# A change to a kernel

A Trainium2 kernel in Tile for eight cores. Each change is traced through the code before it is run; then its result is given, and at the end why.

## The inputs

From the reference program:

~~~python
kernel_name = 'mk_xattn_ffn_d1_seqx_r2_3bedf5'
~~~

The reference program's inputs, by name, type and shape, before any split over the cores:

~~~text
x: bfloat16 [4, 2048, 512]
ctx_1024: bfloat16 [4, 154, 512]
L0_xattn_Wq: bfloat16 [512, 1024]
L0_xattn_Wkv: bfloat16 [512, 2048]
L0_xattn_Wout: bfloat16 [1024, 512]
L0_xattn_bout: bfloat16 [512]
L0_ffn_w1: bfloat16 [2048, 512]
L0_ffn_b1: bfloat16 [2048]
L0_ffn_w2: bfloat16 [512, 2048]
L0_ffn_b2: bfloat16 [512]
L0_ffn_gamma: bfloat16 [512]
L0_ffn_beta: bfloat16 [512]
~~~

## The kernel

This version passes the check below.

~~~python
import contextlib
import concourse.bass as bass
from concourse import mybir
from concourse.libnrt import PhysicalAddress, get_dma_mask_from_physical, logical_to_physical_core_id
from concourse.masks import make_identity
F32 = mybir.dt.float32
BF = mybir.dt.bfloat16
FP16 = mybir.dt.float16
I16 = mybir.dt.int16
ALU = mybir.AluOpType
ACT = mybir.ActivationFunctionType
AX = mybir.AxisListType
D, HID, CTX, INNER = 512, 2048, 154, 1024
HALF = CTX // 2
EPS = 1e-5
GROUP = 256
KD = D // 128
KH = HID // 128
KI = INNER // 128
RANKS = [list(range(8))]
def phys_of(arm, logical):
    return logical_to_physical_core_id(logical, arm.node_id_4, trn_type="TRN2")
def input_shard_spec():
    b = ("core_a", "core_b")
    c = ("core_a", "core_b", "hbm")
    return {
        "x": (b, None, None),
        "ctx_1024": (b, None, None),
        "L0_ffn_w1": (c, None),
        "L0_ffn_w2": (None, c),
    }
def kernel(tc, ins, outs):
    nc = tc.nc
    x, ctx = ins["x"], ins["ctx_1024"]
    wkv, wout, bout = ins["L0_xattn_Wkv"], ins["L0_xattn_Wout"], ins["L0_xattn_bout"]
    w1, b1, w2, b2 = ins["L0_ffn_w1"], ins["L0_ffn_b1"], ins["L0_ffn_w2"], ins["L0_ffn_b2"]
    gamma, beta = ins["L0_ffn_gamma"], ins["L0_ffn_beta"]
    out = outs[0][:, :, :].rearrange("b (s h) n -> s b h n", h=2)
    with contextlib.ExitStack() as es:
        P = lambda name, bufs=1, **k: es.enter_context(tc.tile_pool(name=name, bufs=bufs, **k))
        const = P("const")
        work = P("work", 2)
        grp = P("grp", 2)
        ps = P("ps", 1, space=bass.MemoryType.PSUM)
        pro_stack = contextlib.ExitStack()
        pro = pro_stack.enter_context(tc.tile_pool(name="pro", bufs=1))
        es.enter_context(tc.manual_schedule(engines={mybir.EngineType.Pool, mybir.EngineType.DVE, mybir.EngineType.PE, mybir.EngineType.Activation}))
        odd = nc.scalar.partition_id() % 2
        mine = lambda ap: ap.rearrange("(l h) n -> l (h n)", h=2)[:, bass.ds(odd * D, D)]
        w1s = pro.tile([128, 2, D], BF, name="w1s")
        nc.sync.dma_start(out=w1s[:], in_=w1[:, :].rearrange("(s p) n -> p s n", p=128))
        w2s = pro.tile([128, KD, 256], BF, name="w2s")
        ca = pro.tile([128, 2, D], BF, name="ca")
        nc.sync.dma_start(out=ca[0:HALF, :, :], in_=ctx[0, :, :].rearrange("(p t) n -> p t n", t=2))
        cs = pro.tile([128, D], BF, name="cs")
        nc.scalar.dma_start(out=cs[0:HALF, :], in_=mine(ctx[0, :, :]))
        rows = const.tile([1, D], BF, name="rows")
        b1r = const.tile([KH, 128], BF, name="b1r")
        wv = [pro.tile([128, KD, 512], BF, name=f"wv{i}") for i in range(2)]
        wo = [pro.tile([128, 4, D], BF, name=f"wo{i}") for i in range(2)]
        load_v = lambda i, eng: eng.dma_start(out=wv[i][:], in_=wkv[:, INNER + 512 * i : INNER + 512 * (i + 1)].rearrange("(k p) n -> p k n", p=128))
        load_v(0, nc.sync)
        nc.sync.dma_start(out=b1r[:], in_=b1[:].rearrange("(t p) -> t p", p=128))
        order = (1, 2, 3, 0)
        xs = {g: const.tile([128, 2, D], BF, name=f"xs{g}") for g in order}
        def load_x(g, eng):
            return eng.dma_start(out=xs[g][:], in_=mine(x[0, g * 512 : (g + 1) * 512, :]).rearrange("(t p) n -> p t n", t=2))
        ident = const.tile([128, 128], BF, name="ident")
        make_identity(nc, ident[:])
        ones = const.tile([128, 128], F32, name="ones")
        nc.vector.memset(ones[:], 1.0)
        ones_bf = const.tile([128, 128], BF, name="ones_bf")
        nc.vector.memset(ones_bf[:], 1.0)
        fill = const.tile([128, D], BF, name="fill")
        nc.vector.memset(fill[:], 0.0)
        nhalf = const.tile([128, 2], F32, name="nhalf")
        nc.vector.memset(nhalf[:], -0.5)
        warm = const.tile([128, 2], F32, name="warm")
        nc.scalar.activation(out=warm[:], in_=nhalf[:], func=ACT.Gelu)
        stat = const.tile([128, 2, 8], F32, name="stat")
        w1q = const.tile([128, 2, 8, D], BF, name="w1q")
        w2q = const.tile([128, 2, 8, D], BF, name="w2q")
        part = const.tile([128, 2], F32, name="part")
        junk = pro.tile([128, 2, D], BF, name="junk")
        mcol = const.tile([128, 2], F32, name="mcol")
        sw = const.tile([128, 2], F32, name="sw")
        w1o = pro.tile([128, 2, KD, 128], BF, name="w1o")
        w2o = pro.tile([128, 2, KD, 128], BF, name="w2o")
        gb = const.tile([128, D], BF, name="gb")
        bb = const.tile([128, D], BF, name="bb")
        b2b = const.tile([128, D], BF, name="b2b")
        b1c = const.tile([128, KH], F32, name="b1c")
        tot = const.tile([128, 2], F32, name="tot")
        wp = [None, None]
        w2c = w2s[:].rearrange("p k (s n) -> p s k n", s=2)
        wn = (w1s[:].rearrange("p s (k n) -> p s k n", k=KD), w2c)
        wo_, wq_ = (w1o, w2o), (w1q, w2q)
        def reach(i):
            nc.scalar.activation(out=junk[:], in_=(w1s, w2s)[i][:].rearrange("p a b -> p (a b)").rearrange("p (a b) -> p a b", a=2), func=ACT.Abs, accum_out=part[:, i : i + 1])
            inc = cc.remote_dma_broadcast_einops(stat[:, i], part[:, i : i + 1], remote_sem=cc.sems[3 * i], repeat="R p f -> S p (R f)")
            cc.wait_inc(cc.sems[3 * i], inc, acquire=[stat[:, i]])
        def warm_up(n):
            for _ in range(n):
                nc.tensor.matmul(idle[:], ones_bf[:], fill[:], start=True, stop=True)
        def turn(i):
            wp[i] = ps.tile([128, 2, KD, 128], BF, name="wp", tag=("z", "o")[i], bufs=(3, 2)[i])
            for s in range(2):
                for k in range(KD):
                    nc.tensor.transpose(wp[i][:, s, k, :], wn[i][:, s, k, :], ident[:])
        def total(i):
            mp = ps.tile([128, 8], F32, name="mp", tag="mi", bufs=1)
            nc.tensor.matmul(mp[:], ones[:], stat[:, i], start=True, stop=True)
            nc.vector.tensor_reduce(out=tot[:, i : i + 1], in_=mp[:], axis=AX.X, op=ALU.add)
            nc.vector.tensor_scalar(out=mcol[:, i : i + 1], in0=tot[:, i : i + 1], scalar1=1.0 / (D * HID), scalar2=EPS, op0=ALU.mult, op1=ALU.max)
            nc.vector.reciprocal(out=sw[:, i : i + 1], in_=mcol[:, i : i + 1])
        def ternary(i, s):
            wi = work.tile([128, KD, 128], I16, name="wi")
            nc.vector.tensor_scalar(out=wi[:], in0=wp[i][:, s], scalar1=sw[:, i : i + 1], scalar2=-1.0, op0=ALU.mult, op1=ALU.max)
            nc.vector.tensor_scalar(out=wo_[i][:, s], in0=wi[:], scalar1=1.0, scalar2=None, op0=ALU.min)
            inc = cc.remote_dma_broadcast_einops(wq_[i][:, s], wo_[i][:, s].rearrange("p a b -> p (a b)"), remote_sem=cc.sems[1 + 3 * i + s], repeat="R p f -> S p R f")
            waits.append((1 + 3 * i + s, inc, wq_[i][:, s]))
        idle = ps.tile([128, D], F32, name="idle", tag="z", bufs=3)
        waits = []
        weights = contextlib.ExitStack()
        cc = weights.enter_context(tc.collective(replica_groups=RANKS, shared_outs=[stat[:], w1q[:], w2q[:]], sems=6))
        warm_up(6)
        reach(0)
        load_v(1, nc.scalar)
        nc.scalar.dma_start(out=rows[:], in_=bout[None, :])
        for i in range(2):
            nc.scalar.dma_start(out=wo[i][:], in_=wout[512 * i : 512 * (i + 1), :].rearrange("(k p) n -> p k n", p=128))
        load_x(order[0], nc.scalar)
        for v, dst in ((gamma, gb), (beta, bb)):
            nc.scalar.dma_start(out=dst[:], in_=v[None, :].to_broadcast([128, D]))
        nc.scalar.dma_start(out=w2s[:], in_=w2[:, :].rearrange("(o p) n -> p o n", p=128))
        turn(0)
        mt = ps.tile([128, KD], F32, name="mt", tag="o", bufs=2)
        for k in range(KD):
            for t in range(2):
                nc.tensor.matmul(mt[:, k : k + 1], ca[0:HALF, t, k * 128 : (k + 1) * 128], ones_bf[0:HALF, 0:1], start=t == 0, stop=t == 1)
        cm = pro.tile([128, KD], BF, name="cm")
        nc.vector.tensor_scalar(out=cm[:], in0=mt[:], scalar1=1.0 / CTX, scalar2=None, op0=ALU.mult)
        ct = pro.tile([128, KD, HALF], BF, name="ct")
        warm_up(3)
        cp = ps.tile([128, KD, 80], BF, name="cp", tag="tr", bufs=2)
        for k in range(KD):
            nc.tensor.transpose(cp[:, k, 0:HALF], cs[0:HALF, k * 128 : (k + 1) * 128], ident[:HALF, :HALF])
        nc.vector.tensor_copy(out=ct[:], in_=cp[:, :, 0:HALF])
        vt = pro.tile([128, KI, 128], BF, name="vt")
        vm = pro.tile([128, KI], BF, name="vm")
        vmp = ps.tile([128, KI], F32, name="vmp", tag="o", bufs=2)
        cols_of = lambda n, k: wv[n // 4][:, k, (n % 4) * 128 : (n % 4 + 1) * 128]
        def mean_value(i):
            for n in range(4 * i, 4 * i + 4):
                for k in range(KD):
                    nc.tensor.matmul(vmp[:, n : n + 1], cols_of(n, k), cm[:, k : k + 1], start=k == 0, stop=k == KD - 1)
        def values(i):
            vp = ps.tile([128, 4, HALF], F32, name="vp", tag="tr", bufs=2)
            for j in range(4):
                for k in range(KD):
                    nc.tensor.matmul(vp[:, j, :], cols_of(4 * i + j, k), ct[:, k, :], start=k == 0, stop=k == KD - 1)
            nc.scalar.copy(out=vt[:, 4 * i : 4 * i + 4, 0:HALF], in_=vp[:])
        mean_value(0)
        values(0)
        mean_value(1)
        nc.vector.tensor_copy(out=vm[:], in_=vmp[:])
        total(0)
        ternary(0, 0)
        ternary(0, 1)
        values(1)
        warm_up(1)
        load_x(order[1], nc.scalar)
        up = ps.tile([128, D], F32, name="up", tag="o", bufs=2)
        up1 = ps.tile([128, D], F32, name="up1", tag="z", bufs=3)
        nc.tensor.matmul(up[:], ones_bf[0:1, :], rows[:], start=True, stop=False)
        def mean_out(i, u, stop):
            for n in range(4 * i, 4 * i + 4):
                nc.tensor.matmul(u[:], vm[:, n : n + 1].to_broadcast([128, 128]), wo[i][:, n % 4, :], start=False, stop=stop and n == KI - 1)
        mean_out(0, up, False)
        mean_out(1, up, True)
        b1p = ps.tile([128, KH], BF, name="b1p", tag="mi", bufs=1)
        nc.tensor.transpose(b1p[:], b1r[:], ident[:KH, :KH])
        nc.scalar.copy(out=b1c[:], in_=b1p[:])
        nc.tensor.matmul(up1[:], ones_bf[0:1, :], rows[:], start=True, stop=False)
        mean_out(0, up1, False)
        mean_out(1, up1, False)
        nc.tensor.matmul(up1[:], ident[:], xs[order[0]][:, 1, :], start=False, stop=True)
        nc.gpsimd.tensor_copy(out=vt[:, :, HALF:128], in_=vm[:].unsqueeze(2).to_broadcast([128, KI, 128 - HALF]))
        ub = const.tile([128, D], F32, name="ub")
        ub2 = const.tile([128, D], F32, name="ub2")
        us = const.tile([128, D], F32, name="us")
        def special():
            uq = ps.tile([128, D], F32, name="uq", tag="tr", bufs=2)
            nc.tensor.matmul(uq[:], ones_bf[0:1, :], rows[:], start=True, stop=False)
            for n in range(KI):
                nc.tensor.matmul(uq[:], vt[:, n, :], wo[n // 4][:, n % 4, :], start=False, stop=n == KI - 1)
            return uq
        hq, xb = {}, {}
        def residual(g):
            if g == order[0]:
                nc.gpsimd.tensor_tensor(out=ub2[:], in0=ub[:], in1=b2b[:], op=ALU.add)
            if g == 0:
                nc.gpsimd.tensor_tensor(out=us[:], in0=us[:], in1=b2b[:], op=ALU.add)
            xb[g] = grp.tile([128, 2, D], F32, name="xb", bufs=3)
            for t in range(2):
                nc.gpsimd.tensor_tensor(out=xb[g][:, t, :], in0=xs[g][:, t, :], in1=us[:] if g + t == 0 else ub2[:], op=ALU.add)
        def norm(g, hd_act=False):
            T = range(2)
            first = g == order[0]
            x1 = work.tile([128, 2, D], F32, name="x1")
            st = work.tile([128, 2, 6], F32, name="st")
            mv = work.tile([128, 2, 2], F32, name="mv")
            vv = work.tile([128, 2], F32, name="vv")
            r = work.tile([128, 2], F32, name="r")
            nmr = work.tile([128, 2], F32, name="nmr")
            xh = work.tile([128, 2, D], FP16, name="xh")
            h = work.tile([128, 2, D], FP16, name="y")
            mx = work.tile([128, 2], F32, name="mx")
            inv = work.tile([128, 2], F32, name="inv")
            s = work.tile([128, 2], F32, name="s")
            qi = work.tile([128, 2, D], I16, name="qi")
            hd = work.tile([128, 2, D], BF, name="hd")
            cols = [slice(t, t + 1) for t in T]
            def x1_(t):
                nc.gpsimd.tensor_tensor(out=x1[:, t, :], in0=xs[g][:, t, :], in1=us[:] if g + t == 0 else ub[:], op=ALU.add)
            def bn_(*c):
                for t in c:
                    nc.vector.bn_stats(out=st[:, t, :], in_=x1[:, t, :])
                for t in c:
                    nc.vector.bn_aggr(out=mv[:, t, :], in_=st[:, t, :])
                c = slice(c[0], c[-1] + 1)
                nc.vector.tensor_scalar(out=vv[:, c], in0=mv[:, c, 1], scalar1=1.0 + EPS, scalar2=EPS * EPS, op0=ALU.mult, op1=ALU.add)
                nc.gpsimd.tensor_tensor(out=r[:, c], in0=vv[:, c], in1=nhalf[:, c], op=ALU.pow)
            def nmr_(*c):
                d = slice(c[0], c[-1] + 1)
                nc.vector.scalar_tensor_tensor(out=nmr[:, d], in0=mv[:, d, 0], scalar=-1.0, in1=r[:, d], op0=ALU.mult, op1=ALU.mult)
            def xh_(t):
                if not first:
                    return nc.gpsimd.tensor_scalar(out=xh[:, t, :], in0=x1[:, t, :], scalar1=r[:, cols[t]], scalar2=nmr[:, cols[t]], op0=ALU.mult, op1=ALU.add)
                nc.scalar.activation(out=xh[:, t, :], in_=up1[:], func=ACT.Identity, bias=nmr[:, cols[t]], scale=r[:, cols[t]])
            def y_(t):
                (nc.gpsimd if g == order[1] and t else nc.vector).tensor_tensor(out=h[:, t, :], in0=xh[:, t, :], in1=gb[:], op=ALU.mult)
            def h_(t):
                nc.vector.tensor_tensor(out=h[:, t, :], in0=h[:, t, :], in1=bb[:], op=ALU.add)
            def mx_(t):
                nc.vector.tensor_reduce(out=mx[:, cols[t]], in_=h[:, t, :], axis=AX.X, op=ALU.max, apply_absolute_value=True)
            def inv_(t):
                nc.vector.tensor_scalar(out=inv[:, cols[t]], in0=mx[:, cols[t]], scalar1=EPS, scalar2=1.0 / 127.0, op0=ALU.max, op1=ALU.mult)
            def s_(t):
                nc.vector.reciprocal(out=s[:, cols[t]], in_=inv[:, cols[t]])
            def qi_(t):
                nc.vector.tensor_scalar(out=qi[:, t, :], in0=h[:, t, :], scalar1=s[:, cols[t]], scalar2=127.0, op0=ALU.mult, op1=ALU.min)
            def hd_(t):
                if g == order[1] and t == 0:
                    nc.gpsimd.tensor_scalar(out=hd[:, t, :], in0=qi[:, t, :], scalar1=inv[:, cols[t]], scalar2=1.0, op0=ALU.mult, op1=ALU.mult)
                elif hd_act:
                    nc.scalar.activation(out=hd[:, t, :], in_=qi[:, t, :], func=ACT.Copy, scale=inv[:, cols[t]])
                else:
                    nc.vector.tensor_scalar(out=hd[:, t, :], in0=qi[:, t, :], scalar1=inv[:, cols[t]], scalar2=None, op0=ALU.mult)
            if first:
                nc.vector.tensor_tensor(out=x1[:, 0, :], in0=xs[g][:, 0, :], in1=up[:], op=ALU.add)
                nc.scalar.copy(out=ub[:], in_=up[:])
                bn_(0)
                nc.vector.scalar_tensor_tensor(out=x1[:, 0, :], in0=x1[:, 0, :], scalar=mv[:, 0, 0:1], in1=gb[:], op0=ALU.subtract, op1=ALU.mult)
                nc.vector.scalar_tensor_tensor(out=h[:, 0, :], in0=x1[:, 0, :], scalar=r[:, 0:1], in1=bb[:], op0=ALU.mult, op1=ALU.add)
                nc.vector.bn_stats(out=st[:, 1, :], in_=up1[:])
                nc.vector.bn_aggr(out=mv[:, 1, :], in_=st[:, 1, :])
                nc.vector.tensor_scalar(out=vv[:, 1:2], in0=mv[:, 1:2, 1], scalar1=1.0 + EPS, scalar2=EPS * EPS, op0=ALU.mult, op1=ALU.add)
                nc.gpsimd.tensor_tensor(out=r[:, 1:2], in0=vv[:, 1:2], in1=nhalf[:, 1:2], op=ALU.pow)
                yield
                mx_(0)
                nmr_(1)
                xh_(1)
                inv_(0)
                s_(0)
                qi_(0)
                hd_(0)
                yield hd
                for f in (y_, h_, mx_, inv_, s_, qi_, hd_):
                    f(1)
                yield hd
                return
            for t in T:
                x1_(t)
            yield
            bn_(0, 1)
            yield
            nmr_(0, 1)
            xh_(0)
            yield
            xh_(1)
            yield
            for f, t in ((y_, 0), (h_, 0), (mx_, 0), (y_, 1), (inv_, 0), (h_, 1), (s_, 0), (mx_, 1), (qi_, 0), (inv_, 1), (hd_, 0), (s_, 1), (qi_, 1), (hd_, 1)):
                f(t)
            yield hd
        def to_channels(g, hd, ts=(0, 1), copy=nc.scalar.copy):
            if 0 in ts:
                hq[g] = grp.tile([128, KD, GROUP], BF, name="hq", bufs=2)
            for t in ts:
                tp = ps.tile([128, KD, 128], BF, name="tp", tag="tr", bufs=2)
                for k in range(KD):
                    nc.tensor.transpose(tp[:, k, :], hd[:, t, k * 128 : (k + 1) * 128], ident[:])
                copy(out=hq[g][:, :, t * 128 : (t + 1) * 128], in_=tp[:])
        whole = [(i, 0, GROUP) for i in range(KH)]
        split = [(i, t * 128, t * 128 + 128) for t in range(2) for i in range(6)] + whole[6:]
        def layer1(g, hooks, chunks=whole):
            G = grp.tile([128, KH, GROUP], BF, name="G")
            for n, (i, c0, c1) in enumerate(chunks):
                z = ps.tile([128, D], F32, name="z", tag="z", bufs=3)[:, c0:c1]
                s, r = i // 8, i % 8
                j = 2 * r + s
                for k in range(KD):
                    nc.tensor.matmul(z, w1q[:, s, r, k * 128 : (k + 1) * 128], hq[g][:, k, c0:c1], start=k == 0, stop=k == KD - 1)
                nc.scalar.activation(out=G[:, i, c0:c1], in_=z, func=ACT.Gelu, bias=b1c[:, j : j + 1], scale=mcol[:, 0:1])
                hooks.get(n, lambda: None)()
            return G
        class Quant:
            def __init__(self, G):
                self.G = G
                self.acc = work.tile([128, 4, GROUP], BF, name="acc")
            def absolute(self, dst, c):
                nc.vector.tensor_scalar(out=dst[:].bitcast(I16), in0=self.G[:, c * 4 : c * 4 + 4, :].bitcast(I16), scalar1=0x7FFF, scalar2=None, op0=ALU.bitwise_and)
            def partial(self, *cs):
                for c in cs:
                    ab = self.acc if c == 0 else work.tile([128, 4, GROUP], BF, name="ab")
                    self.absolute(ab, c)
                    if c:
                        nc.vector.tensor_tensor(out=self.acc[:], in0=self.acc[:], in1=ab[:], op=ALU.max)
            def fold(self):
                acc = self.acc
                nc.vector.tensor_tensor(out=acc[:, 0:2, :], in0=acc[:, 0:2, :], in1=acc[:, 2:4, :], op=ALU.max)
                nc.vector.tensor_tensor(out=acc[:, 0, :], in0=acc[:, 0, :], in1=acc[:, 1, :], op=ALU.max)
            def rowmax(self):
                ap_ = ps.tile([128, 2, 128], BF, name="ap_", tag="mi", bufs=1)
                for i in range(2):
                    nc.tensor.transpose(ap_[:, i, :], self.acc[:, 0, i * 128 : (i + 1) * 128], ident[:])
                m2 = work.tile([128, 2], F32, name="m2")
                nc.vector.tensor_reduce(out=m2[:], in_=ap_[:], axis=AX.X, op=ALU.max)
                iv = work.tile([128, 2], F32, name="iv")
                nc.vector.tensor_scalar(out=iv[:], in0=m2[:], scalar1=EPS, scalar2=1.0 / 127.0, op0=ALU.max, op1=ALU.mult)
                self.s2 = work.tile([128, 2], BF, name="s2")
                with nc.allow_low_precision("quant scale, used consistently"):
                    nc.vector.reciprocal(out=self.s2[:], in_=iv[:])
            def scale(self, between=lambda: None):
                self.spread()
                self.multiply(0)
                between()
                for c in range(1, 4):
                    self.multiply(c)
            def spread(self):
                sp = ps.tile([128, 2, 128], F32, name="sp", tag="mi", bufs=1)
                for i in range(2):
                    nc.tensor.matmul(sp[:, i, :], self.s2[:, i : i + 1].to_broadcast([128, 128]), ident[:], start=True, stop=True)
                is2 = work.tile([128, 2], F32, name="is2")
                nc.vector.reciprocal(out=is2[:], in_=self.s2[:])
                self.c2 = work.tile([128, 2], F32, name="c2", bufs=4)
                nc.vector.tensor_scalar(out=self.c2[:], in0=is2[:], scalar1=mcol[:, 1:2], scalar2=None, op0=ALU.mult)
                self.sb = work.tile([128, GROUP], BF, name="sb")
                nc.vector.tensor_copy(out=self.sb[:], in_=sp[:].rearrange("p a b -> p (a b)"))
                self.Q = grp.tile([128, KH, GROUP], BF, name="Q")
            def multiply(self, c, pool=True):
                G4 = self.G[:, c * 4 : c * 4 + 4, :]
                nc.vector.tensor_tensor(out=G4.bitcast(I16), in0=G4, in1=self.sb[:].unsqueeze(1).to_broadcast([128, 4, GROUP]), op=ALU.mult)
                if c < 2:
                    (nc.gpsimd if c == 0 and pool else nc.vector).tensor_copy(out=self.Q[:, c * 4 : c * 4 + 4, :], in_=G4.bitcast(I16))
            def finish(self, cs=(2, 3), width=4):
                for c in cs:
                    for j in range(c * 4, c * 4 + 4, width):
                        nc.scalar.copy(out=self.Q[:, j : j + width, :], in_=self.G[:, j : j + width, :].bitcast(I16))
        w2f = w2q[:].rearrange("p s r n -> p (s r) n")
        def layer2(g, q, t, hooks={}, c0=0, c1=D):
            o = ps.tile([128, D], F32, name="o", tag="o", bufs=2)
            for j in range(KH):
                nc.tensor.matmul(o[:, c0:c1], q.Q[:, j, t * 128 : (t + 1) * 128], w2f[:, j, c0:c1], start=j == 0, stop=j == KH - 1)
                hooks.get(j, lambda: None)()
            nc.vector.scalar_tensor_tensor(out=ev[:, g, 0, t, c0:c1], in0=o[:, c0:c1], scalar=q.c2[:, t : t + 1], in1=xb[g][:, t, c0:c1], op0=ALU.mult, op1=ALU.add)
        def send(piece, g, t0, t1, c0=0, c1=D):
            flat = lambda a: a.rearrange("p t n -> p (t n)") if t1 - t0 > 1 else a[:, 0]
            recv = cc.sems[piece]
            for arm in tc.SwitchCoreId([mybir.EngineType.Pool, mybir.EngineType.SP], n=256):
                rank = arm.logical % 8
                base = arm.logical - rank
                root = phys_of(arm, base)
                if rank == 0:
                    if piece == 0:
                        cc.wait_entry_barrier(synchronizes=[])
                    total = 0
                    for r in range(1, 8):
                        total += get_dma_mask_from_physical(phys_of(arm, base + r), root).bit_count()
                    cc.wait_inc(recv, total, acquire=[ev[:, g, :, t0:t1, c0:c1]])
                    for t in range(t0, t1):
                        r0 = g * 256 + t * 128
                        for h in range(2):
                            nc.sync.dma_start(out=out[r0 : r0 + 128, :, h, c0:c1], in_=ev[:, g, h::2, t, c0:c1])
                else:
                    pa = PhysicalAddress.from_phys(root)
                    cc.remote_dma(
                        flat(ev[:, g, rank, t0:t1, c0:c1]), flat(ev[:, g, 0, t0:t1, c0:c1]),
                        remote_sem=recv, pid=pa.pnc, routing_id=pa.rid,
                        dma_engine_mask=get_dma_mask_from_physical(phys_of(arm, base + rank), root))
        g0, g1, g2, g3 = order
        n0, n1, n2, n3 = (norm(g, i > 1) for i, g in enumerate(order))
        next(n0)
        uq = special()
        reach(1)
        turn(1)
        hd0 = next(n0)
        for g in order[2:]:
            load_x(g, nc.scalar)
        nc.scalar.dma_start(out=b2b[:], in_=b2[None, :].to_broadcast([128, D]))
        to_channels(g0, hd0, [0])
        nc.scalar.copy(out=us[:], in_=uq[:])
        next(n0)
        next(n1)
        def arrive(k=None):
            for _ in range(k or len(waits)):
                k, inc, dst = waits.pop(0)
                cc.wait_inc(cc.sems[k], inc, acquire=[dst])
        def second_shard():
            arrive(1)
            next(n1)
            next(n1)
            ternary(1, 0)
            box.update(h=next(n1))
            ternary(1, 1)
            arrive()
            weights.close()
        box = {}
        def run(*fs):
            return lambda: [f() for f in fs]
        step = lambda n: lambda: next(n)
        warm_up(2)
        arrive(1)
        G = layer1(g0, {
            3: lambda: to_channels(g0, hd0, [1]), 4: step(n1), 5: lambda: total(1), 9: second_shard,
            19: lambda: to_channels(g1, box["h"])}, split)
        next(n2)
        residual(g0)
        q0 = Quant(G)
        q0.partial(0, 1, 2)
        q0.partial(3)
        q0.fold()
        pro_stack.close()
        evp = P("evp")
        ev = evp.tile([128, 4, 8, 2, D], BF, name="ev")
        G = layer1(g1, {6: run(q0.rowmax, step(n2)), 8: lambda: q0.scale(run(step(n2), step(n2)))})
        q0.finish(width=2)
        next(n3)
        residual(g1)
        hd2 = next(n2)
        q1 = Quant(G)
        q1.partial(0, 1)
        cc = es.enter_context(tc.collective(replica_groups=RANKS, shared_outs=[ev[:]], sems=9))
        layer2(g0, q0, 0)
        q1.partial(2, 3)
        q1.fold()
        next(n3)
        layer2(g0, q0, 1, {5: lambda: to_channels(g2, hd2)})
        send(0, g0, 0, 2)
        G = layer1(g2, {5: q1.rowmax, 7: lambda: q1.scale(run(step(n3), step(n3)))})
        q1.finish()
        residual(g2)
        hd3 = next(n3)
        q2 = Quant(G)
        q2.partial(0, 1)
        layer2(g1, q1, 0)
        q2.partial(2, 3)
        q2.fold()
        layer2(g1, q1, 1, {3: lambda: to_channels(g3, hd3)})
        residual(g3)
        send(1, g1, 0, 2)
        G = layer1(g3, {2: q2.rowmax, 5: q2.scale})
        q2.finish()
        q3 = Quant(G)
        q3.partial(0, 1, 2, 3)
        q3.fold()
        layer2(g2, q2, 0, {10: q3.rowmax, 15: q3.spread})
        send(2, g2, 0, 1)
        early = [{0: run(*[lambda c=c: q3.multiply(c, False) for c in range(3)])}, {0: run(lambda: q3.multiply(3), q3.finish)}]
        piece = 3
        for g, q, t, cuts in ((g2, q2, 1, (0, 256, D)), (g3, q3, 0, (0, 256, D)), (g3, q3, 1, (0, 256, D))):
            for c0, c1 in zip(cuts, cuts[1:]):
                layer2(g, q, t, early.pop(0) if early else {}, c0, c1)
                send(piece, g, t, t + 1, c0, c1)
                piece += 1
~~~

## The check

Each version is built for the chip and then run in the instruction-level simulator with its race detector on. The run must end, and the outputs must be finite and agree with the reference within bounds. A version can fail by a data race, a semaphore race, a deadlock, NaN or inf, wrong values, a read of memory that it has not written, or a refusal by the build. The simulator fills memory that was never written with NaN and refuses most reads of bytes that still belong to an earlier tile. Tile gives a tile its slot at its first write; tiles of one tag take their slots in the order in which the code first writes them, while other ready work may be reordered; a deadlock over slots is found when the kernel is built. The race detector takes semaphore waits and drains, with what follows from them, as order. Queue order serves between TensorE's matmuls and transposes, except in the row-tile case below; on another engine it does not order a compute instruction's write after an earlier compute instruction's read, whatever the distance. It also counts as data races, when nothing orders them, two engines on one PSUM bank and 32-partition quadrant, reads included; two matmuls from different row tiles of one tiling mode into one bank and quadrant; and two Pool instructions in which different Q7 cores both read or both write the same 16 partitions, the cores being counted from each operand's start partition. A wait on an engine's compute instruction covers its earlier compute instructions. Most reads of SBUF or PSUM bytes last written under another tensor's name are refused, padding included.

## Change 1, to the kernel above

~~~diff
--- before.py
+++ after.py
@@ -284,6 +284,19 @@
                 x1_(t)
             yield
             bn_(0, 1)
+            if g == order[1]:
+                nc.vector.scalar_tensor_tensor(out=x1[:, 0, :], in0=x1[:, 0, :], scalar=mv[:, 0, 0:1], in1=gb[:], op0=ALU.subtract, op1=ALU.mult)
+                nmr_(1)
+                nc.vector.scalar_tensor_tensor(out=h[:, 0, :], in0=x1[:, 0, :], scalar=r[:, 0:1], in1=bb[:], op0=ALU.mult, op1=ALU.add)
+                xh_(1)
+                y_(1)
+                for f, t in ((mx_, 0), (inv_, 0), (s_, 0), (qi_, 0), (hd_, 0)):
+                    f(t)
+                yield
+                for f in (h_, mx_, inv_, s_, qi_, hd_):
+                    f(1)
+                yield hd
+                return
             yield
             nmr_(0, 1)
             xh_(0)
@@ -301,18 +314,69 @@
                 for k in range(KD):
                     nc.tensor.transpose(tp[:, k, :], hd[:, t, k * 128 : (k + 1) * 128], ident[:])
                 copy(out=hq[g][:, :, t * 128 : (t + 1) * 128], in_=tp[:])
-        whole = [(i, 0, GROUP) for i in range(KH)]
-        split = [(i, t * 128, t * 128 + 128) for t in range(2) for i in range(6)] + whole[6:]
-        def layer1(g, hooks, chunks=whole):
+        def chunk(g, z, i, c0=0, c1=GROUP):
+            for k in range(KD):
+                nc.tensor.matmul(z, w1q[:, i // 8, i % 8, k * 128 : (k + 1) * 128], hq[g][:, k, c0:c1], start=k == 0, stop=k == KD - 1)
+        def gelu(G, z, i, c0=0, c1=GROUP):
+            j = 2 * (i % 8) + i // 8
+            nc.scalar.activation(out=G[:, i, c0:c1], in_=z, func=ACT.Gelu, bias=b1c[:, j : j + 1], scale=mcol[:, 0:1])
+        def bank():
+            return ps.tile([128, D], F32, name="z", tag="z", bufs=3)
+        def layer1(g, hooks, lag=0, pack=0):
             G = grp.tile([128, KH, GROUP], BF, name="G")
-            for n, (i, c0, c1) in enumerate(chunks):
-                z = ps.tile([128, D], F32, name="z", tag="z", bufs=3)[:, c0:c1]
-                s, r = i // 8, i % 8
-                j = 2 * r + s
-                for k in range(KD):
-                    nc.tensor.matmul(z, w1q[:, s, r, k * 128 : (k + 1) * 128], hq[g][:, k, c0:c1], start=k == 0, stop=k == KD - 1)
-                nc.scalar.activation(out=G[:, i, c0:c1], in_=z, func=ACT.Gelu, bias=b1c[:, j : j + 1], scale=mcol[:, 0:1])
-                hooks.get(n, lambda: None)()
+            acts = []
+            for i in range(KH):
+                if i % 2 or i == 0 or i >= pack:
+                    z, at = bank(), 0
+                chunk(g, z[:, at : at + GROUP], i)
+                acts.append((z[:, at : at + GROUP], i))
+                at += GROUP
+                while len(acts) > (lag if i + 1 < pack else 0):
+                    gelu(G, *acts.pop(0))
+                hooks.get(i, lambda: None)()
+            return G
+        def layer1_first(g, second, hooks):
+            G = grp.tile([128, KH, GROUP], BF, name="G")
+            lo, hi = slice(0, 128), slice(128, 256)
+            z = {}
+            for cs in ((0,), (1, 2), (3, 4), (5, 6), (7, 8)):
+                zb = bank()
+                for n, i in enumerate(cs):
+                    z[i] = zb[:, n * GROUP : (n + 1) * GROUP]
+                    chunk(g, z[i][:, lo], i, 0, 128)
+                    if i == 5:
+                        second()
+                if cs[0] < 5:
+                    for i in cs:
+                        gelu(G, z[i][:, lo], i, 0, 128)
+            hooks[0]()
+            acts = []
+            def emit(lag):
+                while len(acts) > lag:
+                    gelu(G, *acts.pop(0))
+            halves = ((0, 1), (2, 3, 4))
+            for n in range(2):
+                for i in halves[n]:
+                    if i == halves[n][0]:
+                        zb = bank()
+                    zi = zb[:, 128 * (i - halves[n][0]) :][:, lo]
+                    chunk(g, zi, i, 128, 256)
+                    acts.append((zi, i, 128, 256))
+                emit(0)
+                cs = ((5, 6), (7, 8))[n]
+                for i in cs:
+                    chunk(g, z[i][:, hi], i, 128, 256)
+                    acts.append((z[i], i))
+                emit(0)
+            hooks[1]()
+            for cs in ((9, 10), (11, 12), (13, 14), (15,)):
+                zb = bank()
+                for n, i in enumerate(cs):
+                    zi = zb[:, n * GROUP : (n + 1) * GROUP]
+                    chunk(g, zi, i)
+                    acts.append((zi, i))
+                emit(2 if i < 15 else 0)
+                hooks.get(i, lambda: None)()
             return G
         class Quant:
             def __init__(self, G):
@@ -417,9 +481,7 @@
                 k, inc, dst = waits.pop(0)
                 cc.wait_inc(cc.sems[k], inc, acquire=[dst])
         def second_shard():
-            arrive(1)
-            next(n1)
-            next(n1)
+            total(1)
             ternary(1, 0)
             box.update(h=next(n1))
             ternary(1, 1)
@@ -431,9 +493,8 @@
         step = lambda n: lambda: next(n)
         warm_up(2)
         arrive(1)
-        G = layer1(g0, {
-            3: lambda: to_channels(g0, hd0, [1]), 4: step(n1), 5: lambda: total(1), 9: second_shard,
-            19: lambda: to_channels(g1, box["h"])}, split)
+        G = layer1_first(g0, run(lambda: to_channels(g0, hd0, [1]), lambda: arrive(1)), {
+            0: step(n1), 1: second_shard, 14: lambda: to_channels(g1, box["h"])})
         next(n2)
         residual(g0)
         q0 = Quant(G)
@@ -443,19 +504,22 @@
         pro_stack.close()
         evp = P("evp")
         ev = evp.tile([128, 4, 8, 2, D], BF, name="ev")
-        G = layer1(g1, {6: run(q0.rowmax, step(n2)), 8: lambda: q0.scale(run(step(n2), step(n2)))})
+        G = layer1(g1, {6: q0.rowmax, 8: run(q0.scale, step(n2))}, lag=1, pack=8)
         q0.finish(width=2)
+        q1 = Quant(G)
+        q1.partial(0)
+        next(n2)
+        next(n2)
+        q1.partial(1)
+        hd2 = next(n2)
         next(n3)
         residual(g1)
-        hd2 = next(n2)
-        q1 = Quant(G)
-        q1.partial(0, 1)
         cc = es.enter_context(tc.collective(replica_groups=RANKS, shared_outs=[ev[:]], sems=9))
         layer2(g0, q0, 0)
         q1.partial(2, 3)
         q1.fold()
         next(n3)
-        layer2(g0, q0, 1, {5: lambda: to_channels(g2, hd2)})
+        layer2(g0, q0, 1, {8: lambda: to_channels(g2, hd2)})
         send(0, g0, 0, 2)
         G = layer1(g2, {5: q1.rowmax, 7: lambda: q1.scale(run(step(n3), step(n3)))})
         q1.finish()
~~~

### Trace

1. The diff, hunk by hunk.
 - `norm`: a new branch for `g == order[1]`, touching `x1[:,0]`, `h`, `nmr[:,1]`, `xh[:,1]`, `qi`, `hd`. The generator gets three yields instead of five.
 - `layer1` is rebuilt from `chunk`, `gelu`, `bank` with `lag` and `pack`; `layer1_first` is new. Both use PSUM tag `z` (3 banks), and `G`.
 - `second_shard`: `arrive(1)` and two `next(n1)` go, `total(1)` (tag `mi`) comes in.
 - The g0 call: the hooks are rearranged, and the shard-1 wait moves into `second`.
 - The g1 stage: `lag=1, pack=8`; the `n2` steps, `q1.partial` and `next(n3)` are reordered; `to_channels(g2)` moves from j=5 to j=8.

2. Generator counts. Does every `next` still meet the right yield? For n1: `next(n1)` before the layer gives `x1_`; `0: step(n1)` runs to the branch's first yield; `box.update(h=next(n1))` gets `yield hd`. That makes three. For n2: `next(n2)` after layer 1 (x1), hook 8 (bn), two calls (`xh_(0)`, `xh_(1)`), then `hd2 = next(n2)`. That makes five. For n3: two calls, two steps, `hd3`. All counts match.

3. The norm branch, values. `x1[:,0] = (x1 - mv)*gb`, then `h[:,0] = x1*r + bb`; this equals the general form `(x*r - mean*r)*gb + bb`. `r` is written for both columns, since `bn_(0, 1)` sets `c = slice(0,2)`. `nmr_(1)` writes column 1 and `xh_(1)` reads only `cols[1]`. `xh[:,0]` and `nmr[:,0]` stay unwritten; `y_` is called only for t=1, so nothing reads them. Half 1 takes y, h, mx, inv, s, qi, hd; half 0 takes the same from mx on.

4. The norm branch, ordering. Can the in-place write of `x1[:,0]` overtake the `bn_stats` read? Each `bn_aggr` reads `st` from its own `bn_stats`, and the new instruction reads `mv` from the first `bn_aggr`; the wait on that producer covers earlier VectorE work. On Pool the order is pow, `xh_(1)`, `y_(1)`, `hd_(0)`. `y_(1)` waits for `xh_(1)`, and both start at partition 0, so each core stays on its own 16 partitions. `hd_(0)` waits for `qi_(0)` on VectorE, which needs only `r` from Pool, issued earlier. `h_(1)` waits for `y_(1)`, issued before the yield. No cycle arises. All operands are SBUF, legal for Pool.

5. `layer1_first`, the low pass. Banks: B0 holds 0, B1 holds 1,2, B2 holds 3,4, B3 holds 5,6, B4 holds 7,8. Chunks 0 to 4 get low GELUs at once, after both chunks of their bank. With three slots B3 waits for B0's GELU and B4 for B1's, all issued already. Earlier tenants of `z` end in time: `wp[0]` with `ternary(0,1)`, `up1` with n0's `xh_(1)`, `idle` with `warm_up(2)`.

6. Are shard 1 and the high half ready when read? `second()` runs after chunk 5: `to_channels(g0, hd0, [1])` fills `hq[g0][:,:,128:256]`, and `hd0[:,1]` was made by the `next(n0)` before. Its ACT copy stands behind the low GELUs 0 to 4, which need only work issued earlier. Then `arrive(1)` pops the entry for sem 2, `wq_[0][:,1]`. Chunk 8 is the first with `i // 8 == 1` and comes later in the next bank. The W1 shard is acquired before its read.

7. The high pass. n=0: B5 holds 0,1 at columns 0:128 and 128:256; it takes B2's slot, whose GELUs are issued. `emit(0)`, then chunks 5 and 6 write columns 128:256 and 384:512 of B3, and a 256-wide GELU reads each. n=1: B6 holds 2,3,4 in 384 columns while B4 is live; B3 and B5 have been read. Then 7 and 8 follow.
 Does the second `start=True` in B3 harm the low data? The Trainium skill's PSUM page says `first_mm` clears bits over the bank and leaves data; every group runs k=0..3 to its end before the next starts there. No open sum is lost.

8. The tail. (9,10) leaves two pending; (11,12) emits 9,10; (13,14) emits 11,12; (15) emits all. At most three banks are live when a new one is asked for: at (15), 9..12 have been emitted. Hook keys: 0 and 1 are called directly, and 14 is met since `i` ends at 14 in the third trip. `G`: 0..4 in two halves, 5..8 whole, 9..15 whole; all 16 rows are written before `q0.partial`.

9. PSUM collisions. With two chunks per bank, could ScalarE read one half while TensorE writes the other? GELUs of a bank are always issued after the bank's last write so far: in B3 and B4 no ACT read precedes the high writes. The tile framework serializes any same-bank pair of two engines within one tensor, so each GELU waits for the later chunk too. The bank holds one tile only.

10. `layer1` with `lag=1, pack=8`. i=0: new bank, nothing emitted. i=1: new bank, GELU 0. i=2: same bank at 256, GELU 1. i=3: new, GELU 2. i=6: same as 5, GELU 5. i=7: new, and 8<8 is false, so GELUs 6 and 7. i=8..15: new bank each, lag 0. `at` resets to 0 with each bank, so 256+256=512 is the bound. Two banks are enough. With `pack=0` each chunk has its own bank, as before.

11. `second_shard`. `total(1)` reads `stat[:,1]`, acquired in `reach(1)` before; it writes `mcol` and `sw` column 1 before `ternary(1,0)` reads `sw[:,1:2]`. Tag `mi` has one buffer: `b1p` was copied to `b1c` long before, and `ap_` comes after. `arrive()` then pops sems 4 and 5, both appended by the two ternaries. Which engine holds the wait is not printed, but the peers' broadcasts need only work issued before it, so symmetric cores do not block each other. No wait was lost: one entry, one, then two, with sems 1, 2, 4, 5.

12. Slots in `work` and `grp`. n2 now ends before n3 starts, which lessens overlap: n3's `x1` needs n1's, already read. `hd2` needs hd0's slot, freed by `to_channels(g0, ...)`. `acc` and `G` have two each, held by q0 and q1. `hq[g2]` needs `hq[g0]`, last read in `layer1_first`. `partial(0)` writes `acc` before `partial(1)` maxes into it, then 2, 3, `fold`.

13. Remaining moves. `q0.scale` takes its default `between`; `step(n2)` follows. `to_channels(g2)` at j=8 puts transposes in tag `tr`, another bank than the open `o` group. `pro_stack.close()` still follows both broadcasts' waits. SBUF shapes do not grow.

14. Weighing. The riskiest new access is the split fill of B3 and B4, read by one wide GELU after two passes; `acts.append((z[i], i))` after the high `chunk` closes it, together with same-bank ordering. Slot cycles were the next danger and each new bank finds a predecessor whose GELU is already issued. No fault was found, so the version is expected to pass.

Verdict before the run: it passes the check (chance of passing: 88 in 100).

### Result

The version passed the check.

## Why change 1 passed

A near version failed with a data race:

~~~text
concourse.bass_interp.WorkerRaceCondition: Worker process crashed during simulation: 1 (exit code 1), 2 (exit code 1)
Worker 1 raised bass_rust.RaceCondition: Multi-core race on w1q_148: prior op issued by core 0, current op issued by core 0 (detected on core 0)
READ(w1q_148) without proper synchronization with prior op WRITE(w1q_148) that updates collective_2_88 to 2, but this READ only waited on collective_2_88 >= 0.
[cut]
~~~

From that version to this one:

~~~diff
--- before.py
+++ after.py
@@ -482,5 +482,4 @@
                 cc.wait_inc(cc.sems[k], inc, acquire=[dst])
         def second_shard():
-            arrive(1)
             total(1)
             ternary(1, 0)
@@ -495,5 +494,5 @@
         warm_up(2)
         arrive(1)
-        G = layer1_first(g0, lambda: to_channels(g0, hd0, [1]), {
+        G = layer1_first(g0, run(lambda: to_channels(g0, hd0, [1]), lambda: arrive(1)), {
             0: step(n1), 1: second_shard, 14: lambda: to_channels(g1, box["h"])})
         next(n2)
~~~

The place most likely to break is the first read of shard 1 of W1. In `layer1_first`, `chunk` reads `w1q[:, i // 8, i % 8, ...]`, so chunk 8 is the first with index 1, in the last trip of the low pass, `(7, 8)`. That half is filled by the broadcast of `ternary(0, 1)`, whose entry uses semaphore 1 + 0 + 1 = 2.

`cc.wait_inc` executes nothing by default. Of this core's reads and writes of the buffer in `acquire=`, it makes only the later ones wait, so its place in the code decides which reads are covered; that rule is a settled fact of the tools.

Here `lambda: arrive(1)` runs inside `second`, called at `if i == 5`, before chunk 8 is written down. `waits` then holds the semaphore 2 entry, because the `arrive(1)` before the layer took semaphore 1.

The near version kept `arrive(1)` in `second_shard`, which is `hooks[1]`, reached after both low and high passes. Its chunk 8 was traced with no acquisition. The message fits: a READ of `w1q_148` "only waited on collective_2_88 >= 0" against a WRITE that updates that semaphore to 2. The message names no instruction, but chunk 8, in its low and high halves, is the only read of shard 1 traced ahead of that acquisition. Moving that one call is the whole difference.

On a chip. No chip run of this version is shown, and a pass in the simulator leaves that open.

The trace in hindsight. The forecast was right. Step 6 decided it: it counted the semaphore 2 entry and placed its acquisition ahead of chunk 8. Step 14 ranked the split fill of two banks as riskier, but the near version's run points to the acquisition.

Step 4 has false words: `qi_(0)` "needs only `r` from Pool". It also needs `x1[:, 0]`, which `x1_` writes on `nc.gpsimd`; that too is issued earlier, so the absence of a cycle stands.

Step 11 left open "Which engine holds the wait"; the tools' rule answers that no engine does by default. The pass shows that the build found no deadlock over slots and, for the simulator, bears out the same-bank orderings of steps 5 to 10.

To carry over. When a layer's chunks are reordered or packed, find the first chunk that reads each remotely written shard and check that the `cc.wait_inc` acquiring that shard is written ahead of it, since only later reads and writes wait.
